# A change to a kernel

A Trainium2 kernel in Tile. Each change is traced through the code before it is run; then its result is given, and at the end why.

## The inputs

The reference program's inputs, by name, type and shape:

~~~text
x: float32 [4, 512, 256]
ctx_1024: float32 [4, 512, 256]
L0_xattn_Wq: float32 [256, 32]
L0_xattn_bq: float32 [32]
L0_xattn_Wk: float32 [256, 32]
L0_xattn_bk: float32 [32]
L0_xattn_Wv: float32 [256, 32]
L0_xattn_bv: float32 [32]
L0_xattn_Wo: float32 [32, 256]
L0_xattn_bo: float32 [256]
L0_ffn_ln_gamma: float32 [256]
L0_ffn_ln_beta: float32 [256]
L0_ffn_Wr: float32 [8, 256]
L0_ffn_W12: float32 [8, 2048, 256]
L0_ffn_W3: float32 [8, 256, 1024]
L1_xattn_Wq: float32 [256, 256]
L1_xattn_bq: float32 [256]
L1_xattn_Wkv: float32 [256, 512]
L1_xattn_bkv: float32 [512]
L1_xattn_Wout: float32 [256, 256]
L1_xattn_bout: float32 [256]
L1_ffn_gate_w: float32 [15, 256]
L1_ffn_fc1_w: float32 [15, 512, 256]
L1_ffn_fc1_b: float32 [15, 512]
L1_ffn_geglu_mult: float32 [15, 256]
L1_ffn_fc2_w: float32 [15, 256, 256]
L1_ffn_fc2_b: float32 [15, 256]
L1_ffn_s_fc1_w: float32 [1024, 256]
L1_ffn_s_fc1_b: float32 [1024]
L1_ffn_s_geglu_mult: float32 [512]
L1_ffn_s_fc2_w: float32 [256, 512]
L1_ffn_s_fc2_b: float32 [256]
~~~

## The kernel

This version passes the check below. Parts that the changes do not touch are left out, as marked.

~~~python
import itertools
import math
from contextlib import ExitStack
import numpy as np
import concourse.bass as bass
import concourse.tile as tile
from concourse import mybir
from concourse.masks import make_identity, make_upper_triangular
from concourse._compat import with_exitstack
F32 = mybir.dt.float32
I32 = mybir.dt.int32
U32 = mybir.dt.uint32
AF = mybir.ActivationFunctionType
ALU = mybir.AluOpType
AX = mybir.AxisListType
ENG = mybir.EngineType
PSUM = bass.MemoryType.PSUM
DRAM = bass.MemoryType.DRAM
P = 128
B, S, D = 4, 512, 256
T = B * S
NT = T // P
TB = S // P
DC = D // P
EPS = 1e-5
ATTN = {
# ... lines 27 to 29 left out
PAIR = 2 * P
E0, K0, F0 = 8, 2, 1024
CAP = max(1, math.ceil(math.ceil(T * K0 * 1.25) / E0))
PAIRS0 = -(-CAP // PAIR)
REGION0 = PAIRS0 * PAIR
SLOTS = E0 * REGION0 + 2 * PAIR
AHEAD = 3
FULL0 = [min((i + 1) * PAIR, CAP) - 1 for i in range(PAIRS0)]
MOST0 = T * K0 // PAIR + E0 - 1
CLAMP = 10000.0
NOWHERE = 1 << 24
E1, K1, F1 = 15, 3, 256
E1S = E1 + 2
FC = F1 // P
PAIRS1 = T // PAIR
EXTRA1 = T * K1 // PAIR - 1
ROW = D + 2
ALWAYS0, THEN0 = 14, (15, 16, 17, MOST0)
ALWAYS1, THEN1 = 15, (16, 17, 19, EXTRA1)
WROW = DC * 2 * F1 + 2 * FC
@with_exitstack
def decoder_kernel(ctx: ExitStack, tc: tile.TileContext, a: dict, out: bass.AP):
    nc = tc.nc
    const = ctx.enter_context(tc.tile_pool(name="const", bufs=1))
    small = ctx.enter_context(tc.tile_pool(name="small", bufs=4))
    dram = ctx.enter_context(tc.tile_pool(name="dram", bufs=1, space=DRAM))
    def after(ins, earlier, reason):
        for e in earlier:
            tc.add_manual_dep(
                ins, e.name,
                mybir.DependencyInfo(mybir.DependencyClass.Sync, mybir.DependencyReason.DATA),
                reason=reason,
            )
    x = [const.tile([P, TB, D], F32, name=f"x{b}") for b in range(B)]
    contexts = [const.tile([P, 2, DC, S], F32, name=f"ctxT{i}") for i in range(B // 2)]
    ctxT = [contexts[b // 2][:, b % 2] for b in range(B)]
    def load(name, eng=None, pool=const, tag=None):
        src = a[name]
        t = pool.tile(list(src.shape), F32, name=tag or name, tag=tag or name)
        (eng or nc.sync).dma_start(t, src)
        return t
    def load_row(name, eng=None):
        src = a[name]
        t = const.tile([P, src.shape[1]], F32, name=name)
        (eng or nc.sync).dma_start(t, src.to_broadcast([P, src.shape[1]]))
        return t
    aw = {}
    def load_attention(L, names):
        for n in names:
            aw[L, n] = (load_row if n in ("bv", "bo") else load)(f"{n}{L}")
# ... lines 80 to 92 left out
    ident = const.tile([P, P], F32, name="ident")
    make_identity(nc, ident)
    upper = const.tile([P, P], F32, name="upper")
    make_upper_triangular(nc, upper, 1.0, diag=False)
    ones = const.tile([P, P], F32, name="ones")
    nc.gpsimd.memset(ones, 1.0)
    slots = dram.tile([SLOTS + E0 * T, ROW], F32, name="slots")
    y0 = dram.tile([K0 * T, D], F32, name="y0")
    xs = dram.tile([E1 * T + 2 * PAIR, ROW], F32, name="xs")
    y1 = dram.tile([K1 * T, D], F32, name="y1")
    w2s = dram.tile([E1S, P, FC * D], F32, name="w2s")
    early = ExitStack()
    w0p = [early.enter_context(tc.tile_pool(name=f"w0{i}", bufs=1)) for i in range(2)]
    w12, w3 = {}, {}
    def load_w0(w, name, src, j, e):
        src = src[bass.ds(e, 1)].rearrange("o p c n -> p (o c) n")
        w[j] = w0p[j % 2].tile(list(src.shape), F32, name=name, tag=name)
        nc.sync.dma_start(w[j], src)
    filling = ExitStack()
    zp = filling.enter_context(tc.tile_pool(name="fill", bufs=1))
    EB = 4
    empty = zp.tile([P, EB, ROW], F32, name="empty")
    nc.vector.memset(empty, 0.0)
    nc.vector.memset(empty[:, :, D : D + 1].bitcast(I32), NOWHERE)
    zero = zp.tile([P, EB * ROW], F32, name="zero")
    nc.vector.memset(zero, 0.0)
    def fill(rows, n, src):
        done = []
        for r in range(0, n, EB * P):
            done.append(
                nc.sync.dma_start(rows[r : r + EB * P, :].rearrange("(p k) d -> p (k d)", p=P), src).ins
            )
            after(done[-1], [inputs], "loads first")
        return done
    zeros = fill(slots, SLOTS, empty.rearrange("p k d -> p (k d)"))
    zerosy = fill(y0, K0 * T, zero[:, : EB * D])
    zeros1 = fill(xs, E1 * T + 2 * PAIR, empty.rearrange("p k d -> p (k d)"))
    filling.close()
    mr = early.enter_context(tc.tile_pool(name="m0rows", bufs=4))
    V, PEP = "beside", "TensorE"
    def layer_norm(i, apply, twice=False):
        n = i.shape[1]
        mv = small.tile([P, n, 2], F32, name="mv", tag="mv")
        for k in range(n):
            if k % 2 == 0:
                yield V
            st = small.tile([P, 6], F32, name="st", tag="st")
            nc.vector.bn_stats(st, i[:, k, :])
            nc.vector.bn_aggr(mv[:, k, :], st)
        yield V
        ve = small.tile([P, n], F32, name="ve", tag="ve")
        if twice:
            nc.vector.tensor_scalar(ve, mv[:, :, 1], 1.0 + EPS, EPS * EPS, ALU.mult, ALU.add)
        else:
            nc.vector.tensor_scalar(ve, mv[:, :, 1], EPS, None, ALU.add)
        r = small.tile([P, n], F32, name="r", tag="r")
        nc.vector.tensor_scalar(r.bitcast(I32), ve.bitcast(I32), 1, None, ALU.logical_shift_right)
        nc.vector.tensor_scalar(r.bitcast(I32), r.bitcast(I32), -1.0, float(0x5F3759DF), ALU.mult, ALU.add)
        t = small.tile([P, n], F32, name="t", tag="t")
        for step in range(3):
            if step == 1:
                yield V
            nc.vector.tensor_tensor(t, r, r, ALU.mult)
            nc.vector.scalar_tensor_tensor(t, t, -0.5, ve, ALU.mult, ALU.mult)
            nc.vector.scalar_tensor_tensor(r, t, 1.5, r, ALU.add, ALU.mult)
        shift = small.tile([P, n], F32, name="shift", tag="shift")
        nc.vector.scalar_tensor_tensor(shift, mv[:, :, 0], -1.0, r, ALU.mult, ALU.mult)
        for k in range(n):
            yield V
            apply(k, r[:, k : k + 1], shift[:, k : k + 1])
    def scaled(o, pt, c):
        g, b = affine0[:, 0, c : c + 1], affine0[:, 1, c : c + 1]
        if c % 2 == 0:
            nc.vector.tensor_scalar(o, pt, g, b, ALU.mult, ALU.add)
        else:
            nc.scalar.activation(o, pt, AF.Identity, bias=b, scale=g)
    class Routing:
        def __init__(self, n, k, gate, rows, fills, new_rows):
            self.n, self.k, self.gate, self.rows, self.fills = n, k, gate, rows, fills
            self.new_rows = new_rows
            self.past, self.puts, self.xT, self.done = {}, [], {}, set()
        def number(self, expert, slot, token, base):
            self.expert, self.slot, self.token, self.base = expert, slot, token, base
    def route(f, b, pool, bank):
        n, K, first = f.n, f.k, f is ffn0
        rows = f.new_rows(b)
        def apply(k, scale, shift):
            nc.scalar.activation(
                rows[k][:, :, :D], x[b][:, k, :].unsqueeze(1).to_broadcast([P, K, D]), AF.Identity,
                bias=shift, scale=scale,
            )
        yield from layer_norm(x[b], apply, twice=first)
        for k in range(TB):
            nc.gpsimd.tensor_copy(rows[k][:, :, D], f.token[:, b * TB + k, :].bitcast(F32))
        xT = f.xT[b]
        for c in range(DC):
            yield PEP
            pt = bank([P, S])
            for k in range(TB):
                nc.tensor.transpose(pt[:, k * P : (k + 1) * P], rows[k][:, 0, c * P : (c + 1) * P], ident)
            if first:
                scaled(xT[:, c, :], pt, c)
            else:
                (nc.vector.tensor_copy if c == 0 else nc.scalar.copy)(xT[:, c, :], pt)
        logits = pool.tile([P, TB, n], F32, name="logits", tag="logits")
        yield PEP
        lg = bank([P, TB, n])
        for k in range(TB):
# ... lines 201 to 210 left out
        m = small.tile([P, TB], F32, name="sm_max", tag="sm_max")
        nc.vector.tensor_reduce(m, logits, AX.X, ALU.max)
        ex = pool.tile([P, TB, n], F32, name="ex", tag="ex")
# ... lines 214 to 216 left out
        top = pool.tile([P, TB, 8], F32, name="top", tag="top")
        index = pool.tile([P, TB, 8], U32, name="index", tag="index")
# ... lines 219 to 224 left out
        number = small.tile([P, TB, K], F32, name="number", tag="number")
        nc.vector.tensor_copy(number, index[:, :, :K])
        chosen = pool.tile([P, TB, K, n], F32, name="chosen", tag="chosen")
        nc.vector.tensor_tensor(
            chosen, f.expert, number.unsqueeze(3).to_broadcast([P, TB, K, n]), ALU.is_equal
        )
        picked = pool.tile([P, TB, n], F32, name="picked", tag="picked")
        nc.vector.tensor_reduce(picked, chosen.rearrange("p t k e -> p t e k"), AX.X, ALU.add)
        past = pool.tile([P, TB + 1, n], F32, name="past", tag="past", bufs=2)
# ... lines 234 to 241 left out
        total = small.tile([P, TB], F32, name="sm_sum", tag="sm_sum")
# ... lines 243 to 246 left out
        weight = pool.tile([P, TB, K], F32, name="weight", tag="weight")
# ... lines 248 to 250 left out
        if not first:
            yield V
            s = small.tile([P, TB], F32, name="top_sum", tag="top_sum")
            nc.vector.tensor_reduce(s, weight, AX.X, ALU.add)
            nc.vector.tensor_scalar(s, s, 1e-20, None, ALU.add)
            nc.vector.reciprocal(s, s)
            nc.vector.tensor_tensor(weight, weight, s.unsqueeze(2).to_broadcast([P, TB, K]), ALU.mult)
            by = pool.tile([P, TB, K, n], F32, name="by", tag="by")
            nc.vector.tensor_tensor(
                by, chosen, weight.unsqueeze(3).to_broadcast([P, TB, K, n]), ALU.mult
            )
            nc.vector.tensor_reduce(comb[:, :, :n], by.rearrange("p t k e -> p t e k"), AX.X, ALU.add)
        yield PEP
        rank = bank([P, TB, n])
        flat = rank.rearrange("p t e -> p (t e)")
# ... lines 266 to 269 left out
        place = pool.tile([P, TB, n], F32, name="place", tag="place")
# ... lines 271 to 281 left out
        at = small.tile([P, TB, K], F32, name="at", tag="at")
        nc.vector.tensor_reduce(at, chosen, AX.X, ALU.add)
        put = [pool.tile([P, K], I32, name=f"put{k}", tag=f"put{k}") for k in range(TB)]
        for k in range(TB):
            for _ in range(K):
                yield V
            nc.gpsimd.tensor_copy(rows[k][:, :, D + 1], weight[:, k, :])
            nc.vector.tensor_copy(put[k], at[:, k, :])
            for j in range(K):
                ins = nc.gpsimd.indirect_dma_start(
                    out=f.rows,
                    out_offset=bass.IndirectOffsetOnAxis(ap=put[k][:, j : j + 1], axis=0),
                    in_=rows[k][:, j, :],
# ... lines 295 to 301 left out
        if not first:
            yield PEP
            pc = bank([P, S])
            for k in range(TB):
                nc.tensor.matmul(
                    pc[: n + 1, k * P : (k + 1) * P], comb[:, k, :], ident, start=True, stop=True
                )
            nc.scalar.copy(combT[:, b * S : (b + 1) * S], pc[: n + 1, :])
        f.done.add(b)
    def listing(f, b, pool, bank, pairs, count, steps, out, taken=None, take=0):
        n, empty = f.n, f.n * pairs
        index, named, earlier = lists
        def tile(name, *shape):
            name = f"list_{name}"
            return pool.tile([P, *shape], F32, name=name, tag=name)
        yield PEP
        number = bank([P, n])
        nc.tensor.matmul(number, ones, f.past[b][:, TB, :], start=True, stop=True)
        more = tile("more", n, steps.shape[1])
        shape = [P, n, steps.shape[1]]
        nc.vector.tensor_tensor(
            more, number.unsqueeze(2).to_broadcast(shape), steps.unsqueeze(1).to_broadcast(shape), ALU.is_gt
        )
        yield V
        extra = tile("extra", n)
        nc.vector.tensor_reduce(extra, more, AX.X, ALU.add)
        if taken:
            less = tile("less", n)
            nc.vector.tensor_scalar(less, taken[1], float(take), None, ALU.min)
            nc.vector.scalar_tensor_tensor(less, taken[0], float(take), less, ALU.min, ALU.subtract)
            nc.vector.tensor_tensor(extra, extra, less, ALU.add)
        below = tile("below", n, n)
        nc.vector.tensor_tensor(
            below, earlier[:, :n, :n], extra.unsqueeze(1).to_broadcast([P, n, n]), ALU.mult
        )
        yield V
        start, end = tile("start", n), tile("end", n)
        nc.vector.tensor_reduce(start, below, AX.X, ALU.add)
        nc.vector.tensor_tensor(end, start, extra, ALU.add)
        one = tile("one", n)
        nc.vector.tensor_scalar(one, start, index, None, ALU.is_le)
        nc.vector.scalar_tensor_tensor(one, end, index, one, ALU.is_gt, ALU.mult)
        yield V
        rows = tile("rows", n)
        nc.vector.tensor_tensor(rows, f.base, start, ALU.subtract)
        if taken:
            nc.vector.tensor_tensor(rows, rows, less, ALU.subtract)
        nc.vector.scalar_tensor_tensor(rows, rows, index, one, ALU.add, ALU.mult)
        nc.vector.tensor_tensor(one, named[:, :n], one, ALU.mult)
        both = tile("both", 2)
        nc.vector.tensor_reduce(both[:, 0:1], one, AX.X, ALU.add)
        nc.vector.tensor_reduce(both[:, 1:2], rows, AX.X, ALU.add)
        nc.vector.tensor_scalar(both[:, 1:2], both[:, 1:2], float(empty), None, ALU.add)
        nc.vector.tensor_copy(out[:, 2 * count :], end[:1, n - 1 : n])
        yield PEP
        flat = bank([1, 2 * count])
        for i in range(2):
            nc.tensor.matmul(
                flat[:, i * count : (i + 1) * count], both[:, i : i + 1], ident[:, :count], start=True, stop=True
            )
        nc.vector.tensor_copy(out[:, : 2 * count], flat)
        if taken is not None:
            return
        f.taken = start, end
    def pipeline(begin, always, then, how_many, fetch, turn, hidden, output, fetch_more=lambda p: None):
        needed = None
        def run(lo, hi):
            nonlocal needed
            for p in range(lo - 2, hi + 1):
# ... lines 371 to 390 left out
    warmed = const.tile([P, 1], F32, name="warmed")
    def warm(f):
        nc.scalar.activation(warmed, ones[:, :1], f)
    def numbers():
        def ramp(name, shape, pattern, base=0):
            t = const.tile([P, *shape], F32, name=name)
            nc.gpsimd.iota(t, pattern=pattern, base=base, channel_multiplier=0, allow_small_or_imprecise_dtypes=True)
            return t
# ... lines 399 to 401 left out
        token0 = const.tile([P, NT, K0], I32, name="token0")
        nc.gpsimd.iota(token0, pattern=[[P, NT], [T, K0]], base=0, channel_multiplier=1)
        slot1 = ramp("slot1", (E1,), [[T, E1]])
        token1 = const.tile([P, NT, K1], I32, name="token1")
        nc.gpsimd.iota(token1, pattern=[[P, NT], [T, K1]], base=0, channel_multiplier=1)
        def choices(t, n, k):
            return t[:, :n].unsqueeze(1).unsqueeze(1).to_broadcast([P, TB, k, n])
        def tiles(t, n):
            return t.unsqueeze(1).to_broadcast([P, TB, n])
        index = const.tile([P, 1], F32, name="index")
        nc.gpsimd.iota(index, pattern=[[0, 1]], base=0, channel_multiplier=1, allow_small_or_imprecise_dtypes=True)
        some0 = ramp("some0", (PAIRS0,), [[PAIR, PAIRS0]])
        full0 = const.tile([P, PAIRS0], F32, name="full0")
# ... lines 415 to 419 left out
        earlier = const.tile([P, E1, E1], F32, name="earlier")
# ... lines 421 to 427 left out
        ffn0.drop, ffn0.some, ffn0.full, ffn1.some = tiles(drop0, E0), some0, full0, some1
        return index, named, earlier
    LEAD = 11
    def attention(L, begin, behind, others=None):
        p = ATTN[L]
        H, HD, G, STEP, HELP = p["H"], p["HD"], p["G"], p["STEP"], p["HELP"]
        W = {n: aw.get((L, n)) for n in ("Wq", "Wk", "Wv", "Wo", "bq", "bk", "bv", "bo", "mask")}
        shared = L == 0
        VR = HD + 1
        pools = ExitStack()
        ap = pools.enter_context(tc.tile_pool(name=f"at{L}", bufs=2))
        wp = pools.enter_context(tc.tile_pool(name=f"atw{L}", bufs=3))
        ps_sc = pools.enter_context(tc.tile_pool(name=f"ps_sc{L}", bufs=6, space=PSUM))
        ps_av = pools.enter_context(tc.tile_pool(name=f"ps_av{L}", bufs=1, space=PSUM))
        ps_m = pools.enter_context(tc.tile_pool(name=f"ps_m{L}", bufs=1, space=PSUM))
        negmax = []
        for s in range(2):
            t = ap.tile([P, TB, P], F32, name=f"negmax{s}", bufs=1)
# ... lines 446 to 448 left out
        VS = 32 if shared else VR
        NV = 2 if shared else B
        for i in range(NV):
            v = ap.tile([P, TB, (H - 1) * VS + 32], F32, name=f"v{i}", bufs=1)
# ... lines 453 to 460 left out
        for i in range(2):
            os.append(ap.tile([P, TB, H * HD + shared], F32, name=f"o{i}", bufs=1))
            if shared:
                nc.gpsimd.memset(os[i][:, :, H * HD :], 1.0)
        banks[0] = lambda shape: ps_m.tile(shape, F32, name="bank", tag="misc")
        xnT, q, k, qa, av, o, oT = {}, {}, {}, {}, {}, {}, {}
        going = []
        def normalize(b):
            yield from begin(b)
            xn = ap.tile([P, TB, D], F32, name="xn", tag="xn", bufs=1)
            xnT[b] = (xn, ap.tile([P, DC, S], F32, name="xnT", tag="xnT", bufs=1))
            def apply(k, scale, shift):
                nc.scalar.activation(xn[:, k, :], x[b][:, k, :], AF.Identity, bias=shift, scale=scale)
            yield from layer_norm(x[b], apply)
            if not shared:
                yield V
                nc.vector.tensor_tensor(x[b], x[b], W["bo"].unsqueeze(1).to_broadcast([P, TB, D]), ALU.add)
        def ahead(shape, t=0):
            if t > -LEAD:
                return ps_m.tile(shape, F32, name="pp", tag="misc")
            return ps_sc.tile(shape, F32, name="pa", tag="sc")
        def turn(b, c):
            xn, t = xnT[b]
            pt = ahead([P, S], 0 if b else -LEAD)
            for i in range(TB):
                nc.tensor.transpose(pt[:, i * P : (i + 1) * P], xn[:, i, c * P : (c + 1) * P], ident)
            nc.scalar.copy(t[:, c, :], pt)
        def values(b, half, at=0):
            v = vs[b % NV]
            kts = range(TB) if shared else range(2 * half, 2 * half + 2)
# ... lines 491 to 516 left out
        def project(b, g, n, at=0):
            rhs = xnT[b][1] if n == "q" else ctxT[b]
            pp = ahead([P, S], at)
            for c in range(DC):
                nc.tensor.matmul(
                    pp, W["W" + n][:, c, g * P : (g + 1) * P], rhs[:, c, :],
                    start=(c == 0), stop=(c == DC - 1),
                )
            for s in range(2):
                if n == "k" and shared and s:
                    k[b, g, s] = k[b, g, 0]
                    continue
                t = wp.tile([P, S], F32, name=n + "T", tag=n + "T", bufs=4 if shared or n == "q" else 12)
                bias, mask = W["b" + n][:, 2 * g + s : 2 * g + s + 1], W["mask"][:, s : s + 1]
                if n == "k" and shared:
                    nc.scalar.activation(t, pp, AF.Identity, bias=bias)
                elif s == 0 or (n == "k" and 0 < b < B - 1):
                    nc.scalar.activation(t, pp, AF.Identity, bias=bias, scale=mask)
                else:
                    nc.vector.tensor_scalar(t, pp, mask, bias, ALU.mult, ALU.add)
                (q if n == "q" else k)[b, g, s] = t
        def maximum(u, i, j2):
# ... lines 539 to 541 left out
            sc = ps_sc.tile([P, S], F32, name="sc", tag="sc")
# ... lines 543 to 550 left out
        def helper(u):
            b, g, s = u
            pt = ps_m.tile([P, S], F32, name="ptm", tag="misc")
            for qt in range(TB):
                nc.tensor.transpose(pt[:, qt * P : (qt + 1) * P], negmax[s][:, qt, :], ident)
            t = wp.tile([P, S], F32, name="qa", tag="qa", bufs=2)
            nc.vector.tensor_tensor(t, pt, q.pop(u), ALU.add)
            qa[u] = t
        es = {}
        def exponential(u, i, j2):
            kt, jj = divmod(i, 2)
            j = 2 * jj + j2
            sc = ps_sc.tile([P, S], F32, name="sct", tag="sc")
            nc.tensor.matmul(
                sc, k[u][32 * j : 32 * j + 32, kt * P : (kt + 1) * P], qa[u][32 * j : 32 * j + 32, :],
                start=True, stop=True,
            )
            t = wp.tile([P, S], F32, name="es", tag="es", bufs=12)
            nc.scalar.activation(t, sc, AF.Exp, scale=p["scale"])
            es[u, kt, j] = t
        def weigh(u, kt):
            b, g, s = u
            first, last = (s == 0, s == 1) if shared else (True, True)
            if kt == 0 and first:
                av[b, g] = ps_av.tile([P, S], F32, name="av", tag="av")
            for j in range(4):
                h = VS * (8 * g + 2 * j + s)
                nc.tensor.matmul(
                    av[b, g][32 * j : 32 * j + 32, :], vs[b % NV][:, kt, h : h + 32],
                    es[u, kt, j],
                    start=(first and kt == 0), stop=(last and kt == TB - 1),
                )
        def divide(u):
            b, g, s = u
            avs = wp.tile([P, S], F32, name="avs", tag="avs", bufs=2)
            nc.scalar.copy(avs, av[b, g])
            def rest():
                pa = ps_m.tile([P, TB, P], F32, name="pa", tag="misc")
# ... lines 589 to 593 left out
                rec = small.tile([P, TB * 4, n], F32, name="rec", tag="rec")
# ... lines 595 to 612 left out
        HO = H * HD + shared
        KO = min(P, HO)
        def turn_back(b, c):
            pt = ps_m.tile([P, S], F32, name="po_t", tag="misc")
            for qt in range(TB):
                nc.tensor.transpose(pt[:KO, qt * P : (qt + 1) * P], o[b][:, qt, c * KO : (c + 1) * KO], ident)
            if c == 0:
                oT[b] = ap.tile([P, G, S], F32, name="oT", tag="oT", bufs=1)
            nc.scalar.copy(oT[b][:KO, c, :], pt[:KO, :])
        def output(b, half):
            po = ps_m.tile([P, 2, D], F32, name="po", tag="misc")
            for i in range(2):
                qt = 2 * half + i
                for c in range(G):
                    nc.tensor.matmul(
                        po[:, i, :], oT[b][:KO, c, qt * P : (qt + 1) * P], W["Wo"][:KO, c, :],
                        start=(c == 0), stop=(c == G - 1),
                    )
            xs = x[b][:, 2 * half : 2 * half + 2, :]
            nc.vector.tensor_tensor(xs, po, xs, ALU.add)
            if half == 1:
                work = behind(b)
                kind = next(work, None)
                if kind:
                    going.append([work, kind, b])
        units = [(b, g, s) for b in range(B) for g in range(G) for s in range(2)]
        N = len(units)
        U = 2 * G
        starts, rest, tasks = {}, {}, []
        def task(lo, hi, f, *needs):
            tasks.append((lo, hi, f, needs))
            return tasks[-1]
        rests = {}
        for n, u in enumerate(units):
            task(8 * n - 3, 8 * n - 1, lambda u=u: helper(u))
            if not shared or u[2] == 1:
                rests[u] = task(8 * n + 10, 8 * n + (12 if shared and u[0] == 1 else 15), lambda u=u: rest.pop(u)())
        for b in range(B):
            at = 8 * U * b - LEAD
            starts[at - 26] = [lambda b=b: normalize(b)]
            turned = [task(at - 14, at - 6, lambda b=b, c=c: turn(b, c)) for c in range(DC)]
            for g in range(G):
                at = 8 * (U * b + 2 * g) - LEAD
                if shared or b == B - 1:
                    lo, hi = (at - 5, at - 1) if b else (at - 21, at - 10)
                else:
                    lo, hi = (-LEAD + 1, 2 * b + g) if b else (-80, -60)
                task(lo, hi, lambda b=b, g=g, lo=lo: project(b, g, "k", lo))
                task(at - 5, at - 1, lambda b=b, g=g: project(b, g, "q", -LEAD if b + g == 0 else 0), *turned)
            at = 8 * U * b
            for half in range(1 if shared else 2):
                lo, hi = (at - 10, at + 2) if shared else (-32, -26) if b else (-70, -40)
                task(lo, hi, lambda b=b, half=half, lo=lo: values(b, half, lo))
            end = at + 8 * U
            back = [
                task(end + 3, end + (5 if shared and b == 1 else 10), lambda b=b, c=c: turn_back(b, c), *[r for u, r in rests.items() if u[0] == b])
                for c in range(G)
            ]
            for half in range(2):
                task(end + 4, end + (7 if shared and b == 1 else 14) + half, lambda b=b, half=half: output(b, half), *back)
        def choose(t, pending):
            able = [w for w in pending if w[0] <= t and not any(y in pending for y in w[3])]
            return min(able, key=lambda w: w[1], default=None)
        def meets(t, pending, every):
            pending = list(pending)
            while pending:
                one = choose(t, pending) if every or t % 2 == 0 else None
                if one:
                    pending.remove(one)
                if any(w[1] <= t for w in pending):
                    return False
                t += 1
            return True
        steps, t, pending = {}, min(w[0] for w in tasks), list(tasks)
        while pending:
            near = [y for y in pending if y[0] < t + 24]
            if t % 2 == 0 or t > 8 * N or not meets(t + 1, near, False):
                one = choose(t, pending)
                if one:
                    pending.remove(one)
                    steps[t] = one[2]
            assert not any(w[1] <= t for w in pending), (L, t)
            t += 1
        t, last = min(min(steps), min(starts)), max(max(steps), 8 * N + 12)
        pieces = None
        with tc.manual_schedule(engines={ENG.PE, ENG.DVE, ENG.Activation}):
            while t <= last or (others and (going or pieces)):
                for j2 in range(2):
                    n, i = divmod(t + LEAD, 8)
                    if 0 <= n < N:
                        maximum(units[n], i, j2)
# ... lines 704 to 707 left out
                if 0 <= n < N and i % 2 == 0:
                    u = units[n]
                    weigh(u, i // 2)
                    if i == 6 and (not shared or u[2] == 1):
                        rest[u] = divide(u)
                if t == 4 - LEAD:
                    warm(AF.Exp)
                free = t not in steps
                if not free:
                    steps[t]()
                for start in starts.get(t, []):
                    work = start()
                    going.append([work, next(work), None])
                for w in list(going):
                    for _ in range(2 if others and (w[2] == 1 or t > 8 * N) else 1):
                        if w[1] == PEP:
                            if not free:
                                break
                            free = False
                        w[1] = next(w[0], None)
                        if w[1] is None:
                            going.remove(w)
                            break
                if others and t == 8 * N + 2:
                    pieces = others(ps_sc, wp, ap)
                if pieces and next(pieces, V) is V:
# ... lines 734 to 738 left out
    def begin0(b):
        if b == 0:
            lists.extend(numbers())
        return iter(())
    banks = [None]
    def bank(shape):
        return banks[0](shape)
    def rows_of(t):
        return [t[:, k] for k in range(TB)]
    ffn0 = Routing(
        E0, K0, wr0, slots, zeros, lambda b: rows_of(mr0.tile([P, TB, K0, ROW], F32, name="rows", tag="rows"))
    )
    ffn1 = Routing(E1, K1, gw, xs, zeros1, None)
    ahead0 = const.tile([1, 2 * AHEAD + 1], I32, name="ahead0")
    list0 = const.tile([1, 2 * MOST0 + 1], I32, name="list0")
    NF = F0 // P
# ... lines 755 to 757 left out
    def fetch0(j):
        rows0[j] = mr.tile([P, 2, ROW], F32, name="rows0", tag="rows0")
        at, i, n = (ahead0, j, AHEAD) if j < AHEAD else (list0, j - AHEAD, MOST0)
        r = nc.sync.value_load(at[0:1, n + i : n + i + 1], min_val=0, max_val=E0 * PAIRS0)
        src = pairs0[bass.ds(r, 1)].rearrange("o p s d -> p (o s) d")
        after(nc.sync.dma_start(rows0[j], src).ins, ffn0.puts, "rows in the slots")
        experts0[j] = nc.sync.value_load(at[0:1, i : i + 1], min_val=0, max_val=E0 - 1)
    def fetch_w12(j):
        load_w0(w12, "w12", a["W12T"], j, experts0[j])
    def fetch_w3(j):
        load_w0(w3, "w3", a["W3T"], j, experts0[j])
    def turn0(j, new):
        pt = new["pt"]()
        for c in range(DC):
            for i in range(2):
                nc.tensor.transpose(
                    pt[:, c, i * P : (i + 1) * P], rows0[j][:, i, c * P : (c + 1) * P], ident
                )
        rT0[j] = new["rT"]()
        for c in range(DC):
            scaled(rT0[j][:, c, :], pt[:, c, :], c)
# ... lines 779 to 796 left out
        hT, w, rows = hT0.pop(j), w3.pop(j), rows0.pop(j)
# ... lines 798 to 818 left out
    def some_pairs(psum, sbuf, _):
        def score():
            return psum.tile([P, S], F32, name="ahead", tag="sc")
        def mine(tag, bufs):
            return sbuf.tile([P, S], F32, name="ahead", tag=tag, bufs=bufs)
# ... lines 824 to 846 left out
    mr0 = routing.enter_context(tc.tile_pool(name="m0r", bufs=2))
    ml0 = routing.enter_context(tc.tile_pool(name="m0l", bufs=1))
    def behind0(b):
        ffn0.xT[b] = mr0.tile([P, DC, S], F32, name="xT0", tag="xT0", bufs=1)
# ... lines 851 to 862 left out
    ml1 = routing.enter_context(tc.tile_pool(name="m0m", bufs=1))
    attention(0, begin0, behind0, some_pairs)
    routing.close()
    with ExitStack() as first:
        ps_h = first.enter_context(tc.tile_pool(name="ps_h", bufs=2, space=PSUM))
        ps_y = first.enter_context(tc.tile_pool(name="ps_y", bufs=2, space=PSUM))
        ps_t = first.enter_context(tc.tile_pool(name="ps_t", bufs=2, space=PSUM))
        mw = first.enter_context(tc.tile_pool(name="m0w", bufs=2))
        w2r = {}
        def load_w2(j):
            w2r[j] = []
            j -= AHEAD
            for e in range(2 * j, 2 * j + 2) if j < 4 else (j + 4,):
                if e < E1S:
                    t = mw.tile([P, FC, D], F32, name="w2r", tag="w2r", bufs=4)
                    nc.sync.dma_start(t, a["fc2T"][e])
                    w2r[j + AHEAD].append((e, t))
        def scale_w2(j):
            for e, t in w2r.pop(j):
                o = mw.tile([P, FC, D], F32, name="w2o", tag="w2o")
                for f in range(FC):
                    nc.scalar.mul(o[:, f, :], t[:, f, :], mult1[:, e, f : f + 1])
                nc.sync.dma_start(w2s[e], o.rearrange("p f d -> p (f d)"))
        new = dict(
            pt=lambda: ps_t.tile([P, DC, PAIR], F32, name="prt", tag="prt"),
            pg=lambda: ps_h.tile([P, PAIR], F32, name="pg", tag="pg"),
            pu=lambda: ps_h.tile([P, PAIR], F32, name="pu", tag="pu"),
            py=lambda: ps_y.tile([P, D], F32, name="py", tag="py"),
            rT=lambda: mw.tile([P, DC, PAIR], F32, name="rT0", tag="rT0"),
            hT=lambda: mw.tile([P, NF, PAIR], F32, name="hT", tag="hT"),
            sg=lambda: mw.tile([P, PAIR], F32, name="sg", tag="sg"),
            ysb=lambda: mw.tile([P, D], F32, name="ysb", tag="ysb", bufs=6),
            parts=NF,
        )
        def fetch(j):
            fetch0(j)
            load_w2(j)
            fetch_w12(j)
        def hidden(j):
            for _ in hidden0(j, new):
                pass
            scale_w2(j)
        def output(j):
            for _ in output0(j, new):
                pass
# ... lines 908 to 914 left out
    mr1 = m1.enter_context(tc.tile_pool(name="m1r", bufs=1))
    for b in range(B):
        ffn1.xT[b] = mr1.tile([P, DC, S], F32, name=f"xT1_{b}")
    combT = mr1.tile([E1 + 1, T], F32, name="combT")
    comb = mr1.tile([P, TB, E1 + 1], F32, name="comb")
    nc.gpsimd.memset(comb[:, :, E1:], 1.0)
    list1 = mr1.tile([1, 2 * EXTRA1 + 1], I32, name="list1")
    def weights(pool, e, tag=None, bufs=None):
        if tag:
            w = pool.tile([P, WROW], F32, name=tag, tag=tag, bufs=bufs)
            w2 = pool.tile([P, FC * D], F32, name=tag + "2", tag=tag + "2", bufs=bufs)
# ... lines 926 to 966 left out
    def biases(b, new):
        for k in range(TB):
            t = b * TB + k
            pb = new["p"]()[:, :D]
            nc.tensor.matmul(pb, combT[:, t * P : (t + 1) * P], fc2b, start=True, stop=True)
            nc.vector.tensor_tensor(x[b][:, k, :], pb, x[b][:, k, :], ALU.add)
            if k % 2 == 1:
                yield PEP
    class Slices:
        def __init__(self, t):
            self.t, self.at = t, 0
        def tile(self, shape, dtype, **_):
            n = math.prod(shape[1:])
            t = self.t[:, self.at : self.at + n]
            self.at += n
            return t if len(shape) == 2 else t.rearrange("p (a b) -> p a b", b=shape[2])
    with tc.tile_pool(name="m0y", bufs=2) as my:
        def combine(b):
            yrs = []
            for k in range(K0):
                yr = my.tile([P, TB, D], F32, name="yr0", tag="yr0")
                r = k * T + b * S
                read = nc.sync.dma_start(yr, y0[r : r + S, :].rearrange("(k p) d -> p k d", p=P))
                after(read.ins, adds0, "all results")
                yrs.append(yr)
            for yr in yrs:
                yield V
                nc.vector.tensor_tensor(x[b], x[b], yr, ALU.add)
        def new_rows(b):
            if b < B - 1:
                return rows_of(mr1.tile([P, TB, K1, ROW], F32, name="rows", tag="rows"))
            spare = [norms[0].tile([P, TB, D], F32, name="xn", tag="xn", bufs=1)]
            spare.append(norms[0].tile([P, DC, S], F32, name="xnT", tag="xnT", bufs=1))
            spare += [my.tile([P, TB, D], F32, name="yr0", tag="yr0") for _ in range(2)]
            return [
                t.rearrange("p a b -> p (a b)")[:, : K1 * ROW].rearrange("p (k r) -> p k r", k=K1) for t in spare
            ]
        ffn1.new_rows = new_rows
        def behind1(b):
            if b == B - 2:
                for i in range(2):
                    both.append(weights(contexts[i].rearrange("p b c n -> p (b c n)"), E1 + i))
            yield from route(ffn1, b, mr1, bank)
            if b == B - 1:
                yield from listing(ffn1, b, Slices(tiles1[0]()), bank, PAIRS1, EXTRA1, ffn1.some, list1)
                listed.append(b)
        def some_shared(psum, sbuf, normed):
            def mine(tag, bufs):
                return sbuf.tile([P, S], F32, name="shared", tag=tag, bufs=bufs)
            def halves():
                return [mine("es", 12) for _ in range(FC)]
            new = dict(
                p=lambda: psum.tile([P, S], F32, name="shared", tag="sc"),
# ... lines 1020 to 1032 left out
    mp = m1.enter_context(tc.tile_pool(name="m1p", bufs=1))
    ps1 = m1.enter_context(tc.tile_pool(name="ps1", bufs=2, space=PSUM))
    def hidden(aT, w1, b1, rhs, n):
        for f in range(FC):
            pg = ps1.tile([P, S], F32, name="pg1", tag="pg")
            pv = ps1.tile([P, S], F32, name="pv1", tag="pv")
# ... lines 1039 to 1044 left out
            gl = mp.tile([P, S], F32, name="gl", tag="gl", bufs=2)
# ... lines 1046 to 1052 left out
    def fetch1(p):
        if p in rows1s:
            return
        rows1s[p] = mp.tile([P, 2, ROW], F32, name="rows1", tag="rows1", bufs=5)
# ... lines 1057 to 1069 left out
    def turn1(p):
        pt = ps1.tile([P, DC, PAIR], F32, name="ptp", tag="pt")
        for c in range(DC):
            for i in range(2):
                nc.tensor.transpose(
                    pt[:, c, i * P : (i + 1) * P], rows1s[p][:, i, c * P : (c + 1) * P], ident
                )
        rTs[p] = mp.tile([P, DC, PAIR], F32, name="rTp", tag="rTp", bufs=2)
        nc.vector.tensor_copy(rTs[p], pt)
    def hidden1(p):
        w1, _, b1 = w1s[p]
        aT1s[p] = mp.tile([P, FC, PAIR], F32, name="aTp", tag="aTp", bufs=2)
        for _ in hidden(aT1s[p], w1, b1, rTs.pop(p), PAIR):
            pass
    adds = []
    def output1(p):
        aT, (_, w2, _), rows = aT1s.pop(p), w1s.pop(p), rows1s.pop(p)
        py = ps1.tile([P, 2, D], F32, name="pyp", tag="py")
        ysb = mp.tile([P, 2, D], F32, name="ysb1", tag="ysb1", bufs=4)
# ... lines 1089 to 1107 left out
    new = dict(
        p=lambda: ps1.tile([P, S], F32, name="p", tag=next(turns)),
        gl=lambda: mp.tile([P, S], F32, name="gl", tag="gl", bufs=2),
        aT=lambda: [mp.tile([P, S], F32, name="aTs", tag="aTs", bufs=4) for _ in range(FC)],
# ... lines 1112 to 1125 left out
    for step in (shared_expert, biases):
        for _ in step(B - 1, new):
            pass
    for b in range(B):
        for k in range(K1):
            yr = mp.tile([P, TB, D], F32, name="yr1", tag="yr1", bufs=3)
# ... lines 1132 to 1137 left out
def _chunks(w, L):
    p = ATTN[L]
    w = w.reshape(-1, p["G"], 4, 2 * p["HD"])
    o = np.zeros((w.shape[0], p["G"], 4, 32), np.float32)
    o[:, :, :, : 2 * p["HD"]] = w
    return o.reshape(w.shape[0], -1)
def _units(v, L, helper):
    p = ATTN[L]
    o = np.zeros((p["G"], 2, 4, 32), np.float32)
    v = v.reshape(p["G"], 4, 2, p["HD"])
    for s in range(2):
        for r in (0, 1) if L == 0 and helper else (s,):
            o[:, s, :, r * p["STEP"] : r * p["STEP"] + p["HD"]] = v[:, :, r]
        o[:, s, :, p["HELP"][s]] = helper
    return np.ascontiguousarray(o.reshape(-1, P).T)
def _rows(w):
    return np.ascontiguousarray(w.reshape(-1, P, w.shape[1]).transpose(1, 0, 2))
# ... lines 1155 to 1157 left out
    def tokens(v):
        return np.ascontiguousarray(v.reshape(B, TB, P, D).transpose(0, 2, 1, 3))
# ... lines 1160 to 1172 left out
    for L, (wq, wk, wv, wo, bq, bk, bv, bo) in attn.items():
# ... lines 1174 to 1199 left out
    def parts(v, n):
        return v.reshape(E1S, -1, P, n).transpose(0, 2, 1, 3).reshape(E1S, P, -1)
# ... lines 1202 to 1207 left out
def kernel(**inputs):
    import concourse.bacc as bacc
    from concourse.bass_utils import run_bass_kernel_spmd
    nc = bacc.Bacc("TRN2", target_bir_lowering=False, num_devices=1)
    host = {f"in_{k}_dram": v for k, v in _arrays(inputs).items()}
    a = {k[3:-5]: nc.dram_tensor(k, v.shape, F32, kind="ExternalInput").ap() for k, v in host.items()}
    out = nc.dram_tensor("out_0_dram", (B, P, TB, D), F32, kind="ExternalOutput").ap()
    with tile.TileContext(nc) as tc:
        decoder_kernel(tc, a, out)
    r = run_bass_kernel_spmd(nc, [host], core_ids=[0])
    got = np.asarray(r.results[0]["out_0_dram"])
    return np.ascontiguousarray(got.transpose(0, 2, 1, 3).reshape(B, S, D))
~~~

## The check

Each version is built for the chip and then run in the instruction-level simulator with its race detector on. The run must end, and the outputs must be finite and agree with the reference within bounds. A version can fail by a data race, a semaphore race, a deadlock, NaN or inf, wrong values, a read of memory that it has not written, or a refusal by the build. The simulator fills memory that was never written with NaN and refuses most reads of bytes that still belong to an earlier tile. Tile gives a tile its slot at its first write; tiles of one tag take their slots in the order in which the code first writes them, while other ready work may be reordered; a deadlock over slots is found when the kernel is built.

## Change 1, to the kernel above

~~~diff
--- before.py
+++ after.py
@@ -129,13 +129,12 @@
     zeros1 = fill(xs, E1 * T + 2 * PAIR, empty.rearrange("p k d -> p (k d)"))
     filling.close()
     mr = early.enter_context(tc.tile_pool(name="m0rows", bufs=4))
-    V, PEP = "beside", "TensorE"
+    V, ACT, PEP, LITTLE = "VectorE", "ScalarE", "TensorE", "little"
     def layer_norm(i, apply, twice=False):
         n = i.shape[1]
         mv = small.tile([P, n, 2], F32, name="mv", tag="mv")
         for k in range(n):
-            if k % 2 == 0:
-                yield V
+            yield V
             st = small.tile([P, 6], F32, name="st", tag="st")
             nc.vector.bn_stats(st, i[:, k, :])
             nc.vector.bn_aggr(mv[:, k, :], st)
@@ -150,15 +149,14 @@
         nc.vector.tensor_scalar(r.bitcast(I32), r.bitcast(I32), -1.0, float(0x5F3759DF), ALU.mult, ALU.add)
         t = small.tile([P, n], F32, name="t", tag="t")
         for step in range(3):
-            if step == 1:
-                yield V
+            yield V
             nc.vector.tensor_tensor(t, r, r, ALU.mult)
             nc.vector.scalar_tensor_tensor(t, t, -0.5, ve, ALU.mult, ALU.mult)
             nc.vector.scalar_tensor_tensor(r, t, 1.5, r, ALU.add, ALU.mult)
         shift = small.tile([P, n], F32, name="shift", tag="shift")
         nc.vector.scalar_tensor_tensor(shift, mv[:, :, 0], -1.0, r, ALU.mult, ALU.mult)
         for k in range(n):
-            yield V
+            yield ACT
             apply(k, r[:, k : k + 1], shift[:, k : k + 1])
     def scaled(o, pt, c):
         g, b = affine0[:, 0, c : c + 1], affine0[:, 1, c : c + 1]
@@ -228,8 +226,10 @@
         nc.vector.tensor_tensor(
             chosen, f.expert, number.unsqueeze(3).to_broadcast([P, TB, K, n]), ALU.is_equal
         )
+        yield V
         picked = pool.tile([P, TB, n], F32, name="picked", tag="picked")
         nc.vector.tensor_reduce(picked, chosen.rearrange("p t k e -> p t e k"), AX.X, ALU.add)
+        yield V
         past = pool.tile([P, TB + 1, n], F32, name="past", tag="past", bufs=2)
         if b == 0:
             nc.vector.memset(past[:, 0, :], 0.0)
@@ -255,6 +255,7 @@
             nc.vector.tensor_scalar(s, s, 1e-20, None, ALU.add)
             nc.vector.reciprocal(s, s)
             nc.vector.tensor_tensor(weight, weight, s.unsqueeze(2).to_broadcast([P, TB, K]), ALU.mult)
+            yield V
             by = pool.tile([P, TB, K, n], F32, name="by", tag="by")
             nc.vector.tensor_tensor(
                 by, chosen, weight.unsqueeze(3).to_broadcast([P, TB, K, n]), ALU.mult
@@ -284,7 +285,7 @@
         put = [pool.tile([P, K], I32, name=f"put{k}", tag=f"put{k}") for k in range(TB)]
         for k in range(TB):
             for _ in range(K):
-                yield V
+                yield LITTLE
             nc.gpsimd.tensor_copy(rows[k][:, :, D + 1], weight[:, k, :])
             nc.vector.tensor_copy(put[k], at[:, k, :])
             for j in range(K):
@@ -427,6 +428,7 @@
         ffn1.number(choices(named, E1, K1), tiles(slot1, E1), token1, base1)
         ffn0.drop, ffn0.some, ffn0.full, ffn1.some = tiles(drop0, E0), some0, full0, some1
         return index, named, earlier
+    RATE, COST = 0.9, 0.6
     LEAD = 11
     def attention(L, begin, behind, others=None):
         p = ATTN[L]
@@ -464,7 +466,7 @@
                 nc.gpsimd.memset(os[i][:, :, H * HD :], 1.0)
         banks[0] = lambda shape: ps_m.tile(shape, F32, name="bank", tag="misc")
         xnT, q, k, qa, av, o, oT = {}, {}, {}, {}, {}, {}, {}
-        going = []
+        going, normed = [], set()
         def normalize(b):
             yield from begin(b)
             xn = ap.tile([P, TB, D], F32, name="xn", tag="xn", bufs=1)
@@ -473,14 +475,18 @@
                 nc.scalar.activation(xn[:, k, :], x[b][:, k, :], AF.Identity, bias=shift, scale=scale)
             yield from layer_norm(x[b], apply)
             if not shared:
-                yield V
-                nc.vector.tensor_tensor(x[b], x[b], W["bo"].unsqueeze(1).to_broadcast([P, TB, D]), ALU.add)
+                for i in range(0, TB, 2):
+                    yield V
+                    xs = x[b][:, i : i + 2, :]
+                    nc.vector.tensor_tensor(xs, xs, W["bo"].unsqueeze(1).to_broadcast([P, 2, D]), ALU.add)
+            normed.add(b)
         def ahead(shape, t=0):
             if t > -LEAD:
                 return ps_m.tile(shape, F32, name="pp", tag="misc")
             return ps_sc.tile(shape, F32, name="pa", tag="sc")
         def turn(b, c):
             xn, t = xnT[b]
+            assert b in normed
             pt = ahead([P, S], 0 if b else -LEAD)
             for i in range(TB):
                 nc.tensor.transpose(pt[:, i * P : (i + 1) * P], xn[:, i, c * P : (c + 1) * P], ident)
@@ -530,7 +536,7 @@
                 bias, mask = W["b" + n][:, 2 * g + s : 2 * g + s + 1], W["mask"][:, s : s + 1]
                 if n == "k" and shared:
                     nc.scalar.activation(t, pp, AF.Identity, bias=bias)
-                elif s == 0 or (n == "k" and 0 < b < B - 1):
+                elif s == 0 or not shared and (n == "q" or 0 < b < B - 1):
                     nc.scalar.activation(t, pp, AF.Identity, bias=bias, scale=mask)
                 else:
                     nc.vector.tensor_scalar(t, pp, mask, bias, ALU.mult, ALU.add)
@@ -639,17 +645,17 @@
         N = len(units)
         U = 2 * G
         starts, rest, tasks = {}, {}, []
-        def task(lo, hi, f, *needs):
-            tasks.append((lo, hi, f, needs))
+        def task(lo, hi, f, *needs, cost=0.0):
+            tasks.append((lo, hi, f, needs, cost))
             return tasks[-1]
         rests = {}
         for n, u in enumerate(units):
-            task(8 * n - 3, 8 * n - 1, lambda u=u: helper(u))
+            task(8 * n - 3, 8 * n - 1, lambda u=u: helper(u), cost=0.7)
             if not shared or u[2] == 1:
-                rests[u] = task(8 * n + 10, 8 * n + (12 if shared and u[0] == 1 else 15), lambda u=u: rest.pop(u)())
+                rests[u] = task(8 * n + 10, 8 * n + (12 if shared and u[0] == 1 else 15), lambda u=u: rest.pop(u)(), cost=0.7)
         for b in range(B):
             at = 8 * U * b - LEAD
-            starts[at - 26] = [lambda b=b: normalize(b)]
+            starts[at - (29 if shared else 34)] = [lambda b=b: normalize(b)]
             turned = [task(at - 14, at - 6, lambda b=b, c=c: turn(b, c)) for c in range(DC)]
             for g in range(G):
                 at = 8 * (U * b + 2 * g) - LEAD
@@ -658,7 +664,10 @@
                 else:
                     lo, hi = (-LEAD + 1, 2 * b + g) if b else (-80, -60)
                 task(lo, hi, lambda b=b, g=g, lo=lo: project(b, g, "k", lo))
-                task(at - 5, at - 1, lambda b=b, g=g: project(b, g, "q", -LEAD if b + g == 0 else 0), *turned)
+                task(
+                    at - 5, at - 1, lambda b=b, g=g: project(b, g, "q", -LEAD if b + g == 0 else 0), *turned,
+                    cost=0.8 if shared else 0.0,
+                )
             at = 8 * U * b
             for half in range(1 if shared else 2):
                 lo, hi = (at - 10, at + 2) if shared else (-32, -26) if b else (-70, -40)
@@ -669,7 +678,7 @@
                 for c in range(G)
             ]
             for half in range(2):
-                task(end + 4, end + (7 if shared and b == 1 else 14) + half, lambda b=b, half=half: output(b, half), *back)
+                task(end + 4, end + (7 if shared and b == 1 else 14) + half, lambda b=b, half=half: output(b, half), *back, cost=0.7)
         def choose(t, pending):
             able = [w for w in pending if w[0] <= t and not any(y in pending for y in w[3])]
             return min(able, key=lambda w: w[1], default=None)
@@ -690,11 +699,11 @@
                 one = choose(t, pending)
                 if one:
                     pending.remove(one)
-                    steps[t] = one[2]
+                    steps[t] = one[2], one[4]
             assert not any(w[1] <= t for w in pending), (L, t)
             t += 1
         t, last = min(min(steps), min(starts)), max(max(steps), 8 * N + 12)
-        pieces = None
+        pieces, credit = None, 0.0
         with tc.manual_schedule(engines={ENG.PE, ENG.DVE, ENG.Activation}):
             while t <= last or (others and (going or pieces)):
                 for j2 in range(2):
@@ -713,17 +722,24 @@
                 if t == 4 - LEAD:
                     warm(AF.Exp)
                 free = t not in steps
+                credit = min(credit + RATE, 2 * RATE)
                 if not free:
-                    steps[t]()
+                    steps[t][0]()
+                    credit -= steps[t][1]
                 for start in starts.get(t, []):
                     work = start()
                     going.append([work, next(work), None])
-                for w in list(going):
-                    for _ in range(2 if others and (w[2] == 1 or t > 8 * N) else 1):
+                for w in sorted(going, key=lambda w: w[2] is not None):
+                    hurry = t > 8 * N or t < -LEAD or shared and w[2] in (0, 1)
+                    for _ in range(2 if others and (shared and w[2] == 1 or t > 8 * N) else 1):
                         if w[1] == PEP:
                             if not free:
                                 break
                             free = False
+                        if w[1] in (V, PEP):
+                            if credit < COST and not hurry:
+                                break
+                            credit -= COST
                         w[1] = next(w[0], None)
                         if w[1] is None:
                             going.remove(w)
@@ -990,8 +1006,10 @@
                 after(read.ins, adds0, "all results")
                 yrs.append(yr)
             for yr in yrs:
-                yield V
-                nc.vector.tensor_tensor(x[b], x[b], yr, ALU.add)
+                for i in range(0, TB, 2):
+                    yield V
+                    xs = x[b][:, i : i + 2, :]
+                    nc.vector.tensor_tensor(xs, xs, yr[:, i : i + 2, :], ALU.add)
         def new_rows(b):
             if b < B - 1:
                 return rows_of(mr1.tile([P, TB, K1, ROW], F32, name="rows", tag="rows"))
~~~

### Trace

1. The hunks in order.
- Yield kinds become V, ACT, PEP, LITTLE.
- `layer_norm` yields V before every `bn_stats` and every Newton step, and ACT before each `apply`: 8 V + 4 ACT, where it had 4 + 4.
- `route` gains a V before `picked`, one after it and one before `by`. The put yields become LITTLE.
- `RATE, COST = 0.9, 0.6` are added.
- `normalize` adds `bo` in two halves and records `normed`; `turn` asserts it.
- `project` sends more q copies to ScalarE.
- Tasks carry a cost. Normalization starts at `at - 29` or `at - 34`, where it was `at - 26`.
- The main loop keeps a credit, and V and PEP pieces stop below 0.6 unless `hurry`.
- `combine` adds in halves.
No shape, tag or buffer count changes.

2. New operands and names. `x[b][:, i : i + 2, :]`, the matching `yr` slice and the `bo` broadcast to `[P, 2, D]` agree in shape and lie in SBUF. The q copy on ScalarE reads PSUM with [P,1] scale and bias, the form the s == 0 branch uses. `steps[t]` is a pair and is used as `steps[t][0]()`. `w[4]` is read only through `one[4]`. These are legal.

3. Sizes. `ATTN` is left out. The head index `8 * g + 2 * j + s` gives 8 heads per group. For layer 1, `HO` = G·KO over D = 256 fits G = 2, so U = 4, N = 16 and a batch lasts 32 steps. Layer 0 fits G = 1, U = 2, N = 8, 16 steps per batch.

4. Layer 0: is `normed` set before `turn`, and is the single `xn` free before the next `apply`? Starts are -40, -24, -8, 8. There are 12 pieces, one per step, and the start step already takes the first. With credit sufficient, the last piece falls at start + 11: -29, -13, 3, 19. Turns begin no earlier than -25, -9, 7, 23. The first `apply` is at start + 8: -16, 0, 16 for b = 1, 2, 3. The previous turns end by -17, -1, 15. Credit gains 0.3 per V piece, and about one cost of 0.7 or 0.8 falls in a span, so no piece of b = 2 or 3 is stopped. The order holds.

5. Layer 1 has no hurry between -11 and 128. Question: does `route` of batch 0 finish before `route` of batch 1 writes its rows? `mr1` is opened with `bufs=1`, and `new_rows` for b < 3 is `mr1.tile([P, TB, K1, ROW], ... tag="rows")`, so both batches use one slot.

6. Task steps by the printed chooser. Near 39: rest 34, turn_back 35 and 36, helper 37, outputs 38 and 39 (odd steps are taken because deadlines up to 47 crowd). So batch 0's route starts at 39. Then 40 turn, 42 rest, 44 turn, 46 helper, 48 q, 50 rest, 53 helper, 58 rest, 61 helper, 64 q. The next crowd is 66 rest, 67 and 68 turn_back, 69 helper, 70 and 71 outputs, 72 turn. Batch 1's route starts at 71.

7. Route 0's credit, from about 1.1 at the end of 38. Eight V pieces pass at 39..46, four `apply` pieces at 47..50. At 51 (85 - 34) `normalize(3)` starts and is sorted first. It has 4 V from `combine` (if `begin` is only that; its lines are left out), then 8 V, 4 ACT and 2 V. At 51, 52 and 54 both generators advance, so route passes its two transpose PEPs and the logits PEP. At 53 helper leaves 0.5 and both stop. Afterwards normalization takes most: route passes one piece at 56, one at 60, one at 62, one at 64, one at 65. That makes 8 charged pieces.

8. Charged pieces before the puts are 2 + 1 PEP, 2 V around `picked`, 2 V (`top_sum`, `by`) and the `rank` PEP: 8, plus any in left-out lines. If the left-out lines hold at least one, `rank` is still unpassed after 65. PEP also needs `free`, and 66..72 are all task steps. The first free step is 73. Route 0 passes `rank` there at the earliest.

9. The puts follow: 3 LITTLE yields for each of four k, one per step from 74. Their work falls at 76, 79, 82, 85. At each, `rows[k][:, :, D + 1]` is written by GpSimd, `put[k]` by VectorE, and the indirect DMAs read `rows[k]`.

10. Route 1: no V piece at 71 (`normalize(3)` has used up the credit and an output costs 0.7), V pieces at 72 and 73, none at 74 (a rest costs 0.7), then 75..80. That is eight. Its ninth piece is ACT, uncharged: at about 81 ScalarE writes `rows[0][:, :, :D]` of batch 1. Batch 0's last two puts are at 82 and 85. The `rows` slot is still held.

11. Does that wait resolve itself? PE, DVE and Activation are under `manual_schedule`, hence in written order. The ScalarE write at about 81 needs the release of batch 0's rows, which needs the `put` copies on VectorE at 82 and 85. The exponentials of the next three steps, 82, 83, 84, stand behind that write on ScalarE, each step holding two of the six `sc` banks. `weigh` on TensorE also needs their `es`. So the scores for `maximum` at 85 get no bank or stand behind `weigh`, and VectorE, in order, cannot reach the copy at 85. ScalarE waits for VectorE, VectorE for TensorE, TensorE for ScalarE. The Trainium skill's PSUM page gives eight banks in all; these pools take 6 + 1 + 1, so no spare bank exists.

12. Did the older pacing avoid it? Route then had 4 V before its first `apply`, no credit and 7 fewer pieces, so batch 0 was past `rank` before 66 unless the left-out lines hold many yields, and its twelve put pieces ended in the seventies, near or before batch 1's rows. The new stall is what pushes `rank` past the crowd at 66..72.

13. Other places. `normalize(3)` ends near 69 by this count and its turn comes at 72, so the assertion has slack of only two or three steps; extra yields in the unseen `begin` would trip it instead. Layer 0's `behind` for batches 0 and 1 is hurried; its pool choice is in left-out `behind0`. `yr0` has two buffers and `combine` reads both in its own order, which closes.

14. Weighing. Data ordering is kept by Tile, so races and wrong values are unlikely. The first fault met is the cycle over the single `rows` slot in layer 1, around steps 80 to 85, found when the kernel is built. The doubt lies in the left-out `ATTN`, `begin` and unseen yields, which could shift the count by a few steps. The forecast is a deadlock.

Verdict before the run: it deadlocks (chance of passing: 30 in 100).

### Result

The version deadlocked.

~~~text
DeadlockException: Deadlock detected!
Tile rows_7991 (needed by I-8379, InstTensorCopy from kernel.py::184) is waiting for a slot of tag 'rows' (without tag= or offset=, a tile's tag is its name) of pool 'm1r' (bufs=1); all of that tag's slots are held by rows_7216.
Tile sc_8383 (needed by I-8384, InstMatmult from kernel.py::549) is waiting for a slot of tag 'sc' (without tag= or offset=, a tile's tag is its name) of pool 'ps_sc1' (bufs=6); all of that tag's slots are held by sct_8315, sct_8322, sct_8330, sct_8337, sct_8367, sct_8374.
If the tiles on a line above must be live at the same time, raise bufs= for their tag or give some of them another tag.
  line 1233, in kernel: with tile.TileContext(nc) as tc:
~~~

## Trying a fix

Steps 10 and 11 found it: `rows_7991` waits for `rows_7216` in `m1r` (bufs=1), while six `sct` tiles hold the `sc` slots that `sc_8383` needs. A repair must start each layer 1 route after the previous one ends; the shared `comb` also needs that order.

~~~diff
--- before.py
+++ after.py
@@ -1025,4 +1025,6 @@
                 for i in range(2):
                     both.append(weights(contexts[i].rearrange("p b c n -> p (b c n)"), E1 + i))
+            while b and b - 1 not in ffn1.done:
+                yield LITTLE
             yield from route(ffn1, b, mr1, bank)
             if b == B - 1:
~~~

Every use of one batch's `rows` is now written before the next batch's first write, so in-order engines cannot close that cycle, and no memory is added. `LITTLE` costs no credit and needs no free step. Routes 1 to 3 end later by perhaps fourteen steps. The risk is left-out code in `some_shared` that counts on a route having passed by some step; `f.done` suggests that such code waits. A pass is likely. Chance of passing: 77 in 100.

The patched version passed the check.

The pass bears out that the order of the routes was the fault, and the patch cures it; the patched version was not run on a chip. "must start each layer 1 route after the previous one ends" is too strong: the first write of `rows` has to wait, not the layer norm statistics before it. Batch 3 has its own tiles for its rows; it has to wait only before it writes `comb` and the single slots that batch 2 still reads, such as that of `weight`. That overlap is given up. The forecast on `some_shared` guessed at left-out lines.

## Why change 1 failed

A tag with `bufs=1` gives one slot, so a new tile's first write waits for the old tile's last use. On an engine that runs in written order, that write must not precede an instruction that the last use depends on. The slot count and `tc.manual_schedule` in the code give this rule. Nothing explicit protected these lines before the change; the shorter, uncharged route likely kept the order.

On a chip. The build stops while the instructions are being ordered, so no program exists and nothing reaches a chip.

The trace in hindsight. Steps 10 and 11 decided the case, and they hold: batch 0's last puts come after batch 1's first row writes, and the wait closes over the `sc` banks. The message names the Pool copy as waiter, where step 10 followed the ScalarE write to the same tile.

Steps 6 to 10 rested on the unprinted `ATTN` and possible unseen yields, so their exact step numbers stay unconfirmed. Step 12's pacing of the older kernel was partly an estimate. Step 13's doubt over the `normed` assertion is settled: the deadlock comes when the whole kernel has been written out, so the assertion did not trip, and it did not trip in the patched version either.

To carry over. When a change re-paces interleaved generators whose tiles take turns in the slots of one tag, compare the written step of the last use of the tile that holds a slot with that of the first write of the tile that takes it next. On manually scheduled engines, a writer placed before the instructions that free the slot can close a cycle.
